# Two-layer graph network with top-2 expert routing and a stepped feed-forward

A Trainium2 kernel in raw Bass, and a series of changes to it. Each change is traced through the code, then its result is given.

`graph_block` multiplies 26 row tiles of node features by the adjacency matrix in eight panels of three tiles and a ninth panel of two tiles. Each panel streams 13 chunks of two pieces: the Scalar engine rounds a piece into `hi`, the Vector engine subtracts to get `lo`, and the Tensor engine accumulates three matmuls per piece and column half in `acc`. The epilogue of a panel runs inside the chunk loop of the next: `evict`, `turn_back`, `add_s`, `scale`, `add_to_x`, layer-norm statistics and `normalise`. With `route`, the panel after that also computes gate scores, the two best experts, their weights and slots, and scatters them to a table. Counting semaphores order everything, with waits written as multiples of the panel number `p`, and some counters start at one panel's worth.

## The inputs

The reference program's inputs, by name, type and shape:

~~~text
x: float32 [3327, 256]
adj: float32 [3327, 3327]
L0_gnn_W: float32 [256, 256]
L0_ffn_Wg: float32 [8, 256]
L0_ffn_bg: float32 [8]
L0_ffn_W1: float32 [8, 1024, 256]
L0_ffn_b1: float32 [8, 1024]
L0_ffn_W2: float32 [8, 256, 1024]
L0_ffn_b2: float32 [8, 256]
L1_gnn_W: float32 [256, 256]
L1_gnn_b: float32 [256]
L1_ffn_ln_w: float32 [256]
L1_ffn_ln_b: float32 [256]
L1_ffn_W: float32 [256, 256]
L1_ffn_b: float32 [256]
~~~

## The kernel

This version passes the check below. Parts that the changes do not touch are left out, as marked.

~~~python
from contextlib import ExitStack
import concourse.bass as bass
from concourse import mybir
F32 = mybir.dt.float32
F32R = mybir.dt.float32r
U32 = mybir.dt.uint32
I32 = mybir.dt.int32
ALU = mybir.AluOpType
ACT = mybir.ActivationFunctionType
AX = mybir.AxisListType
P = 128
N = 3327
NT = (N + P - 1) // P
NPAD = NT * P
LAST = N - (NT - 1) * P
D = 256
KD = D // P
E = 8
H = 1024
HB = H // P
LN_EPS = 1e-5
STEPS = 30
PT = 3
PANEL = PT * P
PANELS = NT // PT
LT = NT - PANELS * PT
LPANEL = LT * P
CT = 2
CHUNKS = NT // CT
CW = CT * PANEL
LCW = CT * LPANEL
TW = 256
REG = ((N + TW - 1) // TW + 1) * TW
TILES = (2 * N + E * (TW - 1)) // TW
SLOTS = E * REG + (TILES + 1) * TW
ROWS = NPAD + TW
KMAX = (N + TW - 1) // TW
INITP = SLOTS // (2 * TW)
# ... lines 39 to 64 left out
class Chain:
    def __init__(self, eng, sem, passed=None):
        self.eng, self.sem, self.n, self.passed = eng, sem, 0, passed
    def __call__(self, ins):
# ... lines 69 to 72 left out
        else:
            wait_apart(self.eng, self.sem, self.n, self.passed)
def wait_apart(eng, sem, value, passed):
    eng.wait_ge(sem, value)
    eng.sem_inc(passed, 1)
def tensors(nc, stack):
    def sb(name, shape, dt=F32):
        return stack.enter_context(nc.sbuf_tensor(name, shape, dt))
    def ps(name, shape, dt=F32):
        return stack.enter_context(nc.psum_tensor(name, shape, dt))
    return sb, ps
def semaphores(nc, stack, tag):
    held = []
    def clear():
        nc.clear_and_free_semaphores(held)
        nc.all_engine_barrier()
    stack.callback(clear)
    def sem(name):
        held.append(nc.alloc_semaphore(f"{tag}_{name}"))
        return held[-1]
    return sem
# ... lines 94 to 99 left out
        def _(pool):
            pool.memset(g.ident[:], 0.0)
            pool.memset(g.ones[:], 1.0)
            pool.memset(g.negones[:], -1.0)
            pool.memset(g.mhalf[:], -0.5).then_inc(filled, 1)
            pool.wait_ge(filled, 1)
            pool.affine_select(out=g.ident[:], in_=g.ident[:], compare_op=ALU.not_equal, fill=1.0, base=0,
                               pattern=[[-1, P]], channel_multiplier=1)
            pool.affine_select(out=g.before[:], in_=g.ones[:], compare_op=ALU.is_gt, fill=0.0, base=0,
                               pattern=[[1, P]], channel_multiplier=-1)
            pool.affine_select(out=g.valid[:], in_=g.ones[:], compare_op=ALU.is_ge, fill=0.0, base=LAST - 1,
                               pattern=[[0, P]], channel_multiplier=-1).then_inc(filled, 1)
            pool.wait_ge(filled, 2)
def support_block(nc, g, x_in, w0, adjt, adjl, sp_, route):
    with ExitStack() as ctx:
# ... lines 115 to 148 left out
        GROUPS = [(0, 4), (4, 8), (8, CHUNKS)]
# ... lines 150 to 152 left out
        def _(sp):
            sp.dma_start(g.x[:], x_in.rearrange("(t p) d -> p t d", p=P)).then_inc(x_loaded, 16)
            sp.dma_start(w[:], w0.rearrange("(k p) n -> p k n", p=P)).then_inc(w_loaded, 16)
            with sp.Fori(0, PANELS) as p:
                for c in range(CHUNKS):
                    if c in (a for a, _ in GROUPS):
                        sp.wait_ge(chunks_used, p * 3 + group_of[c] + 1)
                    sp.dma_start(ring[:, c, :], adjt[bass.ds((p * CHUNKS + c) * P, P), :]).then_inc(chunk_loaded[c], 16)
            for c in range(CHUNKS):
                if c in (a for a, _ in GROUPS):
# ... lines 163 to 172 left out
        def _(dve):
# ... lines 174 to 191 left out
            with dve.Fori(0, PANELS) as p:
                for k, (a, b) in enumerate(GROUPS):
# ... lines 194 to 197 left out
                    blocks = ring[:, a:b, :].rearrange("p c (q i) -> p i (c q)", i=PANEL)
                    dve.tensor_reduce(part[:, k, :], blocks, AX.X, ALU.add).then_inc(chunks_used, 1)
                dve.wait_ge(chunks_used, p * 3 + 6)
                dve.tensor_reduce(colsum[:, bass.ds(p * PANEL, PANEL)], part[:].rearrange("p k i -> p i k"),
                                  AX.X, ALU.add).then_inc(colsum_done, 1)
            dve.wait_ge(colsum_done, PANELS + 1)
            for k, (a, b) in enumerate(GROUPS):
                for c in range(a, b):
                    dve.wait_ge(chunk_loaded[c], PANELS * 16 + 16)
                blocks = ring[:, a:b, 0:LCW].rearrange("p c (q i) -> p i c q", i=LPANEL)
                dve.tensor_reduce(part[:, k, 0:LPANEL], blocks, AX.XY, ALU.add).then_inc(chunks_used, 1)
            dve.wait_ge(chunks_used, PANELS * 3 + 6)
            dve.tensor_reduce(colsum[:, PANELS * PANEL:NPAD], part[:, :, 0:LPANEL].rearrange("p k i -> p i k"),
# ... lines 211 to 236 left out
        def _(act):
            act.wait_ge(norm_done, 1)
            for t in range(NT + 1):
                if t < NT:
                    if t >= 2:
                        act.wait_ge(tr_done, t - 1)
                    act.activation(xn[:, t % 2, :], g.x[:, t, :], ACT.Identity, bias=negshift[:, t:t + 1],
                                   scale=rstd[:, t:t + 1]).then_inc(xn_done, 1)
                    act.wait_ge(tr_done, t + 1)
                    if t >= 2:
                        act.wait_ge(mm_done, t - 1)
                    act.activation(xnT[:, t % 2], psT[t % 2][:], ACT.Copy).then_inc(xnT_done, 1)
                if t >= 1:
                    act.wait_ge(mm_done, t)
                    act.activation(sp_[:, t - 1, :], psS[(t - 1) % 2][:], ACT.Copy).then_inc(sup_done, 1)
        @block.tensor
        def _(pe):
            pe.wait_ge(w_loaded, 16)
            for t in range(NT):
# ... lines 256 to 264 left out
                for k in range(KD):
                    last = pe.matmul(psS[t % 2][:], xnT[:, t % 2, k, :], w[:, k, :], start=(k == 0), stop=(k == KD - 1))
                last.then_inc(mm_done, 1)
            pe.wait_ge(colsum_done, PANELS + 2)
            for t in range(NT):
                last = pe.matmul(psD[:, t:t + 1], colsum[:, t * P:(t + 1) * P], g.ones[:, 0:1], start=True, stop=True)
            last.then_inc(deg_mm, 1)
def graph_block(nc, g, tag, adjt, adjl, s_row, dinv, column_scale, relu, hn, route=None):
    with ExitStack() as ctx:
        sb, ps = tensors(nc, ctx)
        sem = semaphores(nc, ctx, tag)
        SPLITS = 4
        sh = sb(f"{tag}_sh", [P, NT, D], F32R)
        sl = sb(f"{tag}_sl", [P, NT, D], F32R)
        raw = sb(f"{tag}_raw", [P, CHUNKS, CW])
        hi = sb(f"{tag}_hi", [P, SPLITS, PANEL], F32R)
        lo = sb(f"{tag}_lo", [P, SPLITS, PANEL], F32R)
        out_t = sb(f"{tag}_out_t", [P, KD, PANEL])
        dscale = sb(f"{tag}_dscale", [P, PT])
        plus_s = sb(f"{tag}_plus_s", [P, PT, D])
        delta = sb(f"{tag}_delta", [P, PT, D])
        stats = sb(f"{tag}_stats", [P, PT, 6])
        mv = sb(f"{tag}_mv", [P, PT, 2])
        veps = sb(f"{tag}_veps", [P, PT])
        rstd = sb(f"{tag}_rstd", [P, PT])
        mr = sb(f"{tag}_mr", [P, PT])
# ... lines 291 to 323 left out
        LINKS = 12 + 3 + 1 + PT + 1 + 4
        block = ctx.enter_context(nc.Block())
        def run(eng, panel, finish):
            for p in range(2):
                panel(p, p)
            with eng.Fori(0, (PANELS - 2) // 2) as i:
                for m in (2, 3):
                    panel(i * 2 + m, m)
            panel(PANELS, PANELS)
            finish(PANELS + 1, PANELS + 1)
            if route:
                finish(PANELS + 2, PANELS + 2)
        def width(m):
            return PANEL if m < PANELS else LPANEL
        def split_slot(m, j):
            return (m * NT + j) % SPLITS
        def rows(p, m):
            n = PT if m <= PANELS else LT
            first = (p - 1) * PT
            return n, (slice(first, first + n) if isinstance(p, int) else bass.ds(first, n))
        def routed(m):
            return 0 if m < 2 else PT if m <= PANELS + 1 else LT
        @block.sync
        def _(sp):
            def store(p, m):
                n = routed(m)
                if not route or not n:
                    return
                first = (p - 2) * PT
                tiles = slice(first, first + n) if isinstance(p, int) else bass.ds(first, n)
                rows_of = slice(first * P, (first + n) * P) if isinstance(p, int) else bass.ds(first * P, n * P)
                sp.wait_ge(hn_done, p - 1)
                for to, rows_ in ((route.xn_rows, hn[:, m % 2, 0:n, :]), (route.x_rows, g.x[:, tiles, :])):
                    sp.dma_start(to[rows_of, :].rearrange("(t p) d -> p t d", p=P), rows_).then_inc(stored, 16)
            def finish(p, m):
                store(p, m)
                if route and m == PANELS + 2:
                    sp.wait_ge(stored, 32 * (PANELS + 2))
            def panel(p, m):
                for c in range(CHUNKS):
                    if c == 4:
                        store(p, m)
                    if m >= 1:
                        sp.wait_ge(lo_done, p * NT + ((c + 1) * CT - NT))
                    if m < PANELS:
                        row = (p * CHUNKS + c) * P
                        src = adjt[row:row + P, :] if isinstance(p, int) else adjt[bass.ds(row, P), :]
                    else:
                        src = adjl[c * P:(c + 1) * P, :]
                    sp.dma_start(raw[:, c, 0:CT * width(m)], src).then_inc(chunk_loaded[c], 16)
            run(sp, panel, finish)
        @block.scalar
        def _(act):
            if route:
                for counted, by in ((hback, 1), (gate_done, 1), (slots_done, 1), (slots_used, 1), (stored, 32)):
                    act.sem_inc(counted, by)
            def round_s(c):
                act.wait_ge(s_done, c + 1)
                act.activation(sh[:, c * CT:(c + 1) * CT, :], s_row[:, c * CT:(c + 1) * CT, :],
                               ACT.Copy).then_inc(sh_done, 1)
            def evict(p, m):
                act.wait_ge(mm_done, p * NT)
                if m >= 2:
                    act.wait_ge(tr_done, p - 1)
                w = width(m - 1)
                for d in range(KD):
                    last = act.activation(out_t[:, d, 0:w], acc[(m - 1) % 2][d][:, 0:w], ACT.Copy)
                last.then_inc(evicted, 1)
            def scale(p, m):
                n, _ = rows(p, m)
                act.wait_ge(add_done, p)
                act.wait_ge(dscale_done, p)
                if m >= 2:
                    act.wait_ge(x_done, p - 1)
                for t in range(n):
                    last = act.activation(delta[:, t, :], plus_s[:, t, :], ACT.Relu if relu else ACT.Copy,
                                          scale=dscale[:, t:t + 1])
                last.then_inc(act_done, 1)
            def normalise(p, m):
                n, _ = rows(p, m)
                first = (p - 1) * PT
                act.wait_ge(shift_done, p)
                if route and m >= 2:
                    act.wait_ge(stored, (p - 1) * 32)
                    act.wait_ge(hback, p - 1)
                for t in range(n):
                    tile = slice(first + t, first + t + 1) if isinstance(p, int) else bass.ds(first + t, 1)
                    to = hn[:, (m - 1) % 2, t:t + 1, :] if route else hn[:, tile, :]
                    last = act.activation(to, g.x[:, tile, :], ACT.Identity, scale=rstd[:, t:t + 1],
                                          bias=shift[:, t:t + 1])
                last.then_inc(hn_done, 1)
            def copy_turned(p, m):
                n = routed(m)
                act.wait_ge(hback, p)
                act.wait_ge(gate_done, p - 1)
                act.activation(hT[:, 0:n, :], psT[:, 0:n, D:2 * D], ACT.Copy).then_inc(hT_done, 1)
            def exponent(p, m):
                n = routed(m)
                act.wait_ge(exp_in, p - 1)
                act.activation(ex[:, 0:n], diff[:, 0:n], ACT.Exp).then_inc(exp_out, 1)
            def panel(p, m):
                if m == 0:
                    round_s(0)
                for c in range(CHUNKS):
                    w = width(m)
                    act.wait_ge(chunk_loaded[c], p * 16 + 16)
                    for q in range(CT):
                        j = c * CT + q
                        if m * NT + j >= SPLITS:
                            act.wait_ge(mm_done, p * NT + (j + 1 - SPLITS))
                        act.activation(hi[:, split_slot(m, j), 0:w], raw[:, c, q * w:(q + 1) * w],
                                       ACT.Copy).then_inc(hi_done, 1)
                    if m == 0 and c + 1 < CHUNKS:
                        round_s(c + 1)
                    if m >= 1 and c == 1:
                        evict(p, m)
                    if m >= 1 and c == 7:
                        scale(p, m)
                    if route and m >= 2 and c == 2:
                        copy_turned(p, m)
                    if route and m >= 2 and c == 9:
                        exponent(p, m)
                    if m >= 1 and c == CHUNKS - 1:
                        normalise(p, m)
            def finish(p, m):
                if m == PANELS + 1:
                    evict(p, m)
                if route:
                    copy_turned(p, m)
                if m == PANELS + 1:
                    scale(p, m)
                    normalise(p, m)
                if route:
                    exponent(p, m)
            run(act, panel, finish)
        @block.vector
        def _(dve):
            def scale_s(c):
                for t in range(c * CT, (c + 1) * CT):
                    if column_scale is None:
                        last = dve.tensor_scalar(s_row[:, t, :], s_row[:, t, :], dinv[:, t:t + 1], None, ALU.mult)
                    else:
                        last = dve.scalar_tensor_tensor(out=s_row[:, t, :], in0=s_row[:, t, :], scalar=dinv[:, t:t + 1],
                                                        in1=column_scale[:], op0=ALU.mult, op1=ALU.mult)
                last.then_inc(s_done, 1)
            def rest_of_s(c):
                tiles = slice(c * CT, (c + 1) * CT)
                dve.wait_ge(sh_done, c + 1)
                dve.tensor_tensor(sl[:, tiles, :], s_row[:, tiles, :], sh[:, tiles, :].bitcast(F32),
                                  ALU.subtract).then_inc(sl_done, 1)
            def add_s(p, m):
                n, tiles = rows(p, m)
                if m >= 2:
                    dve.wait_ge(act_done, p - 1)
                dve.tensor_copy(dscale[:, 0:n], dinv[:, tiles]).then_inc(dscale_done, 1)
                dve.wait_ge(tr_done, p)
                if m == 1:
                    dve.wait_ge(s_done, CHUNKS)
                dve.tensor_tensor(plus_s[:, 0:n, :], psT[:, 0:n, 0:D], s_row[:, tiles, :], ALU.add).then_inc(add_done, 1)
            def add_to_x(p, m):
                n, tiles = rows(p, m)
                dve.wait_ge(act_done, p)
                dve.tensor_tensor(g.x[:, tiles, :], g.x[:, tiles, :], delta[:, 0:n, :], ALU.add).then_inc(x_done, 1)
            def statistics(p, m):
                n, tiles = rows(p, m)
                first = (p - 1) * PT
                if m >= 2:
                    dve.wait_ge(aggr_done, p - 1)
                wait_apart(dve, x_done, p, passed)
                for t in range(n):
                    x = g.x[:, first + t, :] if isinstance(p, int) else g.x[:, bass.ds(first + t, 1), :]
                    last = dve.bn_stats(stats[:, t, :], x)
                last.then_inc(st_done, 1)
            def aggregate(p, m):
                n, _ = rows(p, m)
                if m >= 2:
                    dve.wait_ge(shift_done, p - 1)
                wait_apart(dve, st_done, p, passed)
                for t in range(n):
                    last = dve.bn_aggr(mv[:, t, :], stats[:, t, :])
                last.then_inc(aggr_done, 1)
            def chain_from(p, k):
                c = Chain(dve, dchain, passed)
                c.n = (p - 2) * LINKS + k
                return c
            def best_scores(p, m, k):
                n = routed(m)
                bc = [P, n, E]
                chain = chain_from(p, k * 6)
                s = (sc, sc2)[k]
                if k == 0:
                    wait_apart(dve, gate_done, p, passed)
                    wait_apart(dve, slots_used, p - 1, passed)
                    chain(dve.tensor_copy(sc[:, 0:n, :], psR[:, 0, 0:n * E].rearrange("p (t e) -> p t e", e=E)))
                else:
                    chain(dve.scalar_tensor_tensor(out=sc2[:, 0:n, :], in0=hot[0][:, 0:n, :], scalar=-3.0e38,
                                                   in1=sc[:, 0:n, :], op0=ALU.mult, op1=ALU.add))
                chain(dve.tensor_reduce(best[k][:, 0:n], s[:, 0:n, :], AX.X, ALU.max))
                chain(dve.tensor_tensor(work[0][:, 0:n, :], s[:, 0:n, :],
                                        best[k][:, 0:n].unsqueeze(2).broadcast_to(bc), ALU.is_equal))
            def best_expert(p, m, k):
                n = routed(m)
                bc = [P, n, E]
                chain = chain_from(p, k * 6 + 3)
                revb = route.rev[:].unsqueeze(1).broadcast_to(bc)
                chain(dve.tensor_tensor(work[1][:, 0:n, :], work[0][:, 0:n, :], revb, ALU.mult))
                chain(dve.tensor_reduce(first_one[k][:, 0:n], work[1][:, 0:n, :], AX.X, ALU.max))
                chain(dve.tensor_tensor(hot[k][:, 0:n, :], revb,
                                        first_one[k][:, 0:n].unsqueeze(2).broadcast_to(bc), ALU.is_equal))
            def choose(p, m):
                n = routed(m)
                dve.tensor_tensor(diff[:, 0:n], best[1][:, 0:n], best[0][:, 0:n], ALU.subtract).then_inc(exp_in, 1)
                last = dve.tensor_tensor(chosen[:, 0:n, :], hot[0][:, 0:n, :], hot[1][:, 0:n, :], ALU.add)
                if m == PANELS + 2:
                    chain_from(p, 12)(last)
                    last = dve.tensor_scalar(chosen[:, n - 1, :], chosen[:, n - 1, :], g.valid[:, 0:1], None, ALU.mult)
                last.then_inc(chosen_done, 1)
            def count(p, m):
                n = routed(m)
                chain = chain_from(p, 12 + (m == PANELS + 2))
                free = route.free
                wait_apart(dve, rank_done, p - 1, passed)
                chain(dve.tensor_copy(free[:, 0, :], free[:, PT, :]))
                for t in range(n):
                    chain(dve.tensor_tensor(free[:, t + 1, :], free[:, t, :], psR[:, 2, t * E:(t + 1) * E], ALU.add))
            def weigh(p, m):
                n = routed(m)
                first = (p - 2) * PT
                tiles = slice(first, first + n) if isinstance(p, int) else bass.ds(first, n)
                chain = chain_from(p, 13 + n + (m == PANELS + 2))
                wait_apart(dve, exp_out, p - 1, passed)
                chain(dve.tensor_scalar(ex1[:, 0:n], ex[:, 0:n], 1.0, None, ALU.add))
                chain(dve.reciprocal(prob[0][:, 0:n], ex1[:, 0:n]))
                chain(dve.tensor_tensor(prob[1][:, 0:n], ex[:, 0:n], prob[0][:, 0:n], ALU.mult))
                for k in range(2):
                    dve.tensor_copy(meta[:, k, 0:n, 0], route.token[:, tiles])
                    dve.tensor_copy(meta[:, k, 0:n, 1].bitcast(F32), prob[k][:, 0:n])
            def give_slots(p, m):
                n = routed(m)
                chain = chain_from(p, 16 + n + (m == PANELS + 2))
                chain(dve.tensor_tensor(pos[:, 0:n, :], route.free[:, 0:n, :],
                                        psR[:, 1, 0:n * E].rearrange("p (t e) -> p t e", e=E), ALU.add))
                for k in range(2):
                    last = dve.tensor_tensor(work[k][:, 0:n, :], hot[k][:, 0:n, :], pos[:, 0:n, :], ALU.mult)
                    last.then_inc(dchain, 1)
                chain.n = chain.n + 2
                wait_apart(dve, dchain, chain.n, passed)
                for k in range(2):
                    last = dve.tensor_reduce(slot_f[k][:, 0:n], work[k][:, 0:n, :], AX.X, ALU.add)
                    last.then_inc(dchain, 1)
                chain.n = chain.n + 2
                wait_apart(dve, dchain, chain.n, passed)
                for k in range(2):
                    last = dve.tensor_copy(slot[k][:, 0:n], slot_f[k][:, 0:n])
                last.then_inc(slots_done, 1)
            def schedule():
                chain = chain_from(PANELS + 2, LINKS + 1 + LT - PT)
# ... lines 581 to 605 left out
                                               op0=ALU.mult, op1=ALU.add))
                dve.tensor_copy(route.sched[:, 0, :], rowf[2][0:1, :])
                dve.tensor_copy(route.sched[:, 1, :], rowf[3][0:1, :])
            def panel(p, m):
                if m == 0:
                    scale_s(0)
                    scale_s(1)
                    rest_of_s(0)
                for c in range(CHUNKS):
                    w = width(m)
                    for q in range(CT):
                        j = c * CT + q
                        b = split_slot(m, j)
                        dve.wait_ge(hi_done, p * NT + (j + 1))
                        dve.tensor_tensor(lo[:, b, 0:w], raw[:, c, q * w:(q + 1) * w], hi[:, b, 0:w].bitcast(F32),
                                          ALU.subtract).then_inc(lo_done, 1)
                    if m == 0 and c + 2 < CHUNKS:
                        scale_s(c + 2)
                    if m == 0 and c + 1 < CHUNKS:
                        rest_of_s(c + 1)
                    if m >= 1:
                        stage = {5: add_s, 9: add_to_x, 10: statistics, 11: aggregate}.get(c)
                        if stage:
                            stage(p, m)
                    if route and m >= 2:
                        if c in (5, 7):
                            best_scores(p, m, (c - 5) // 2)
                        if c in (6, 8):
                            best_expert(p, m, (c - 6) // 2)
                        stage = {8: choose, 10: count, 11: weigh, 12: give_slots}.get(c)
                        if stage:
                            stage(p, m)
            def finish(p, m):
                if m == PANELS + 1:
                    add_s(p, m)
                    add_to_x(p, m)
                    statistics(p, m)
                    aggregate(p, m)
                if route:
                    for k in range(2):
                        best_scores(p, m, k)
                        best_expert(p, m, k)
                    choose(p, m)
                    count(p, m)
                    weigh(p, m)
                    give_slots(p, m)
                if m == PANELS + 2:
                    schedule()
            run(dve, panel, finish)
        @block.gpsimd
        def _(pool):
            def scale_and_shift(p, m):
                n, _ = rows(p, m)
                wait_apart(pool, aggr_done, p, passed)
                pool.tensor_scalar(veps[:, 0:n], mv[:, 0:n, 1], 1.0, LN_EPS, ALU.mult, ALU.add).then_inc(eps_done, 1)
                if m >= 2:
                    pool.wait_ge(hn_done, p - 1)
                pool.wait_ge(eps_done, p)
                pool.tensor_tensor(rstd[:, 0:n], veps[:, 0:n], g.mhalf[:, 0:n], ALU.pow).then_inc(rstd_done, 1)
                pool.wait_ge(rstd_done, p)
                pool.tensor_tensor(mr[:, 0:n], mv[:, 0:n, 0], rstd[:, 0:n], ALU.mult).then_inc(mr_done, 1)
                wait_apart(pool, mr_done, p, passed)
                pool.tensor_scalar(shift[:, 0:n], mr[:, 0:n], -1.0, 0.0, ALU.mult, ALU.add).then_inc(shift_done, 1)
            def scatter(p, m):
                n = routed(m)
                wait_apart(pool, slots_done, p, passed)
                for t in range(n):
                    rows_ = LAST if m == PANELS + 2 and t == n - 1 else P
                    for k in range(2):
                        pool.indirect_dma_start(route.table,
                                                bass.IndirectOffsetOnAxis(ap=slot[k][0:rows_, t:t + 1], axis=0),
                                                meta[0:rows_, k, t, :], None).then_inc(scattered, 16)
                if m < PANELS + 2:
                    pool.wait_ge(scattered, (p - 1) * (2 * PT * 16))
                    pool.sem_inc(slots_used, 1)
            def panel(p, m):
                if 1 <= m <= PANELS + 1:
                    scale_and_shift(p, m)
                if route and m >= 2:
                    scatter(p, m)
                if route and m == PANELS + 2:
                    pool.wait_ge(scattered, 2 * NT * 16)
            run(pool, panel, panel)
        @block.tensor
        def _(pe):
            def turn_back(p, m):
                n, _ = rows(p, m)
                pe.wait_ge(evicted, p)
                if m >= 2:
                    pe.wait_ge(add_done, p - 1)
                    if route:
                        pe.wait_ge(hT_done, p - 1)
                for t in range(n):
                    for d in range(KD):
                        last = pe.transpose(psT[:, t, d * P:(d + 1) * P], out_t[:, d, t * P:(t + 1) * P], g.ident[:])
                last.then_inc(tr_done, 1)
            def turn_normed(p, m):
                pe.wait_ge(hn_done, p - 1)
                pe.wait_ge(add_done, p - 1)
                for t in range(routed(m)):
                    for k in range(KD):
                        last = pe.transpose(psT[:, t, D + k * P:D + (k + 1) * P], hn[:, m % 2, t, k * P:(k + 1) * P],
                                            g.ident[:])
                last.then_inc(hback, 1)
            def gate(p, m):
                pe.wait_ge(hT_done, p - 1)
                pe.wait_ge(slots_done, p - 1)
                for t in range(routed(m)):
                    to = psR[:, 0, t * E:(t + 1) * E]
                    for k in range(KD):
                        pe.matmul(to, hT[:, t, k * P:(k + 1) * P], route.wg_sb[:, k, :], start=(k == 0), stop=False)
                    last = pe.matmul(to, g.ones[0:1, :], route.bg_sb[0:1, :], start=False, stop=True)
                last.then_inc(gate_done, 1)
            def rank(p, m):
                n = routed(m)
                flat = chosen[:, 0:n, :].rearrange("p t e -> p (t e)")
                pe.wait_ge(chosen_done, p - 1)
                pe.matmul(psR[:, 1, 0:n * E], g.before[:], flat, start=True, stop=True)
                pe.matmul(psR[:, 2, 0:n * E], g.ones[:], flat, start=True, stop=True).then_inc(rank_done, 1)
            def finish(p, m):
                if m == PANELS + 1:
                    if route:
                        turn_normed(p, m)
                    turn_back(p, m)
                elif route:
                    turn_normed(p, m)
                if route:
                    gate(p, m)
                    rank(p, m)
            def panel(p, m):
                w = width(m)
                for c in range(CHUNKS):
                    if m >= 2 and c == 0:
                        pe.wait_ge(evicted, p - 1)
                    if m == 0:
                        pe.wait_ge(sl_done, c + 1)
                    for j in range(c * CT, (c + 1) * CT):
                        pe.wait_ge(lo_done, p * NT + (j + 1))
                        b = split_slot(m, j)
                        for d in range(KD):
                            fs = slice(d * P, (d + 1) * P)
                            for k, (s, a) in enumerate(((sh, hi), (sh, lo), (sl, hi))):
                                last = pe.matmul(acc[m % 2][d][:, 0:w], s[:, j, fs], a[:, b, 0:w],
                                                 start=(j == 0 and k == 0), stop=(j == NT - 1 and k == 2))
                        last.then_inc(mm_done, 1)
                    if route and m >= 2 and c == 0:
                        turn_normed(p, m)
                    if m >= 1 and c == 3:
                        turn_back(p, m)
                    if route and m >= 2 and c == 3:
                        gate(p, m)
                    if route and m >= 2 and c == 8:
                        rank(p, m)
            run(pe, panel, finish)
def experts_block(nc, g, wall, b1, b2, xn_rows, x_rows, table, sched):
    with ExitStack() as ctx:
        sb, ps = tensors(nc, ctx)
        sem = semaphores(nc, ctx, "moe")
        HALF = TW // P
        W1 = KD * H
        WA = 2 * W1
        CHW = 512
        NCH = WA // CHW
        POOL_CH = (3, 7)
# ... lines 770 to 810 left out
        DCH = NCH - len(POOL_CH)
# ... lines 812 to 829 left out
        def _(sp):
# ... lines 831 to 834 left out
            def ahead(t, b, weights=True, small=True, metas=True):
                o = 1 - b
                if weights:
                    sp.wait_ge(wl_done, t * DCH + 2 * DCH)
                    wait_apart(sp, wlp_done, t * len(POOL_CH) + 2 * len(POOL_CH), passed)
                    load_weights(sp, t + 3, o)
                if metas:
                    sp.wait_ge(issued, t + 2)
                    wait_apart(sp, copied, t + 2, passed)
                    load_meta(sp, t + 3, o)
                if small:
                    sp.wait_ge(relu_done, t * HB + 2 * HB)
                    wait_apart(sp, yb_done, t + 3, passed)
                    load_small(sp, t + 2, b)
            ahead(-1, 1, small=False)
# ... lines 850 to 855 left out
        def _(pool):
# ... lines 857 to 861 left out
            def gather(t, b, use):
                wait_apart(pool, meta_loaded[b], use * 16 + 16, passed)
                for h in range(HALF):
                    pool.indirect_dma_start(xg[:, b, h, :], None, xn_rows,
# ... lines 866 to 877 left out
            def step(t, i, b, ahead=True):
# ... lines 879 to 887 left out
                pool.wait_ge(y_done, t + 3)
                wait_apart(pool, added[o], i * 32 + (32 if b == 0 else 64), passed)
                for h in range(HALF):
                    pool.indirect_dma_start(x_rows, bass.IndirectOffsetOnAxis(ap=meta2[:, b, h, 0:1], axis=0),
# ... lines 892 to 899 left out
        def split_high(act, c, b):
            cols = slice(c * CHW, (c + 1) * CHW)
            act.activation(wh[:, b, cols], wraw[:, b, cols], ACT.Copy).then_inc(wh_done, 1)
        @block.scalar
        def _(act):
# ... lines 905 to 907 left out
            act.wait_ge(turned, 1)
            act.activation(xh[:], psX[:], ACT.Copy).then_inc(xh_done, 1)
            def step(t, i, b, ahead=True):
                o = 1 - b
# ... lines 912 to 923 left out
                if ahead:
                    act.wait_ge(turned, t + 2)
                    act.wait_ge(l1_done, t * HB + HB)
                    act.activation(xh[:], psX[:], ACT.Copy).then_inc(xh_done, 1)
                act.wait_ge(yb_done, t + 3)
                act.wait_ge(added[b], i * 32 + 32)
# ... lines 930 to 938 left out
        def _(dve):
# ... lines 940 to 943 left out
            def split_low(c, b):
                cols = slice(c * CHW, (c + 1) * CHW)
                dve.tensor_tensor(wl[:, b, cols], wraw[:, b, cols], wh[:, b, cols].bitcast(F32),
                                  ALU.subtract).then_inc(wl_done, 1)
            for c in range(NCH):
                if c not in POOL_CH:
                    dve.wait_ge(wh_done, c + 1)
                    split_low(c, 0)
            dve.wait_ge(xh_done, 1)
            dve.tensor_tensor(xl[:], psX[:], xh[:].bitcast(F32), ALU.subtract).then_inc(xl_done, 1)
            dve.wait_ge(meta_loaded[0], 16)
            dve.tensor_copy(meta2[:, 0], meta[:, 0]).then_inc(copied, 1)
            def step(t, i, b, ahead=True):
                o = 1 - b
                for k in range(pairs):
# ... lines 959 to 968 left out
                    dve.tensor_tensor(hl[:, blocks, :], hr[:, blocks, :], hh[:, blocks, :].bitcast(F32),
                                      ALU.subtract).then_inc(hl_done, 1)
                if ahead:
                    dve.wait_ge(xh_done, t + 2)
                    dve.tensor_tensor(xl[:], psX[:], xh[:].bitcast(F32), ALU.subtract).then_inc(xl_done, 1)
                    dve.wait_ge(meta_loaded[o], i * 16 + (16 if b == 0 else 32))
                    dve.wait_ge(added[o], i * 32 + (32 if b == 0 else 64))
# ... lines 976 to 1030 left out
def standardise_block(nc, g, x_rows, w1, b1, sp_, rb):
    with ExitStack() as ctx:
# ... lines 1033 to 1064 left out
        FIRST = NT // 2
        @block.sync
        def _(sp):
            rows = x_rows[0:NPAD, :].rearrange("(t p) d -> p t d", p=P)
            sp.dma_start(g.x[:, 0:FIRST, :], rows[:, 0:FIRST, :]).then_inc(x_loaded[0], 16)
            sp.dma_start(g.x[:, FIRST:NT, :], rows[:, FIRST:NT, :]).then_inc(x_loaded[1], 16)
            sp.dma_start(w[:], w1.rearrange("(k p) n -> p k n", p=P)).then_inc(w_loaded, 16)
            sp.dma_start(b[:], b1).then_inc(w_loaded, 16)
        @block.vector
        def _(dve):
# ... lines 1075 to 1089 left out
            for t in range(NT):
                dve.tensor_tensor(sp_[:, t, :], sp_[:, t, :], mean[:], ALU.subtract).then_inc(zc_done, 1)
            dve.wait_ge(var_mm, NT)
            for k in range(KD):
# ... lines 1094 to 1104 left out
        def _(pool):
            chain = Chain(pool, pchain)
            pool.wait_ge(stats_done, 1)
            chain(pool.tensor_tensor(rstd[:], veps[:], g.mhalf[:, 0:NT], ALU.pow))
            chain(pool.tensor_tensor(shift[:], mv[:, :, 0], rstd[:], ALU.mult))
            pool.tensor_scalar(negshift[:], shift[:], -1.0, 0.0, ALU.mult, ALU.add).then_inc(norm_done, 1)
            pool.wait_ge(var_done, 1)
            pool.tensor_tensor(std[:], var[:], half[:], ALU.pow).then_inc(root_done, 1)
        @block.scalar
        def _(act):
            act.wait_ge(norm_done, 1)
            for t in range(NT + 1):
                if t < NT:
# ... lines 1118 to 1122 left out
                    if t >= 2:
                        act.wait_ge(mm_done, t - 1)
                    act.activation(xnT[:, t % 2], psT[t % 2][:], ACT.Copy).then_inc(xnT_done, 1)
                if t >= 1:
                    act.wait_ge(mm_done, t)
                    act.activation(sp_[:, t - 1, :], psZ[(t - 1) % 2][:], ACT.Copy).then_inc(z_done, 1)
            for t in range(NT):
                act.wait_ge(zc_done, t + 1)
# ... lines 1131 to 1138 left out
        def _(pe):
            pe.wait_ge(w_loaded, 32)
            for t in range(NT):
# ... lines 1142 to 1152 left out
                for k in range(KD):
                    pe.matmul(psZ[t % 2][:], xnT[:, t % 2, k, :], w[:, k, :], start=(k == 0), stop=False)
                pe.matmul(psZ[t % 2][:], g.ones[0:1, :], b[0:1, :], start=False, stop=True).then_inc(mm_done, 1)
            column_sum(pe, NT - 1).then_inc(sum_done, 1)
            for t in range(NT):
# ... lines 1158 to 1167 left out
def steps_block(nc, g, wt_in, lw_in, lb_in, b_in, h0, out):
    with ExitStack() as ctx:
        sb, ps = tensors(nc, ctx)
        sem = semaphores(nc, ctx, "ffn")
        Q = 2
        G = NT // Q
        W = Q * D
        BODY = 4
        R = 4
# ... lines 1177 to 1209 left out
        ALL = STEPS * G
        END = (STEPS + 1) * G
        LOW, MM, TANH, U, SILU, STATS, NORM = 1, 3, 4, 4, 5, 6, 8
        block = ctx.enter_context(nc.Block())
        def run(eng, slot):
            for n in range(2 * G):
                slot(n, n, lambda k: k // 2)
            with eng.Fori(0, (STEPS - 2) // BODY) as i:
                for k in range(BODY * G):
                    slot(i * (BODY * G) + (2 * G + k), 2 * G + k, lambda m: i * (BODY * G // 2) + m // 2)
            for n in range(STEPS * G, END + NORM):
                slot(n, n, lambda k: k // 2)
        def tiles(m):
            return slice(m % G * Q, m % G * Q + Q)
        def chained(m, lag):
            return 0 <= m - lag < ALL
        def split(m):
            return m % 2 == 1
# ... lines 1228 to 1231 left out
        def _(sp):
            sp.dma_start(wt[:], wt_in.rearrange("(k p) n -> p k n", p=P)).then_inc(loaded, 16)
            sp.dma_start(lw[:], lw_in).then_inc(loaded, 16)
            sp.dma_start(lb[:], lb_in).then_inc(loaded, 16)
            sp.dma_start(bias[:], b_in).then_inc(loaded, 16)
            for k in range(G):
                sp.wait_ge(summed, k + 1)
                rows = out[k * Q * P:(k + 1) * Q * P, :] if k < G - 1 else out[k * Q * P:k * Q * P + P, :]
                n = Q if k < G - 1 else 1
                sp.dma_start(rows.rearrange("(q p) d -> p q d", p=P), vn[:, k * Q:k * Q + n, :]).then_inc(stored, 16)
            sp.dma_start(out[(NT - 1) * P:N, :], vn[0:LAST, NT - 1, :]).then_inc(stored, 16)
            sp.wait_ge(stored, (G + 1) * 16)
# ... lines 1244 to 1374 left out
        def _(pool):
            def slot(n, m, half):
                if chained(m, STATS):
                    q = tiles(m - STATS)
                    wait_apart(pool, aggr_done, n - STATS + 1, passed)
                    pool.tensor_scalar(veps[:, q], mv[:, q, 1], 1.0, LN_EPS, ALU.mult, ALU.add).then_inc(eps_done, 1)
                    pool.wait_ge(eps_done, n - STATS + 1)
                    pool.tensor_tensor(rstd[:, q], veps[:, q], g.mhalf[:, 0:Q], ALU.pow).then_inc(rstd_done, 1)
                if chained(m, NORM):
                    wait_apart(pool, shift_done, n - NORM + 1, passed)
                    for q in range(Q):
                        t = (m - NORM) % G * Q + q
                        last = pool.tensor_scalar(vn[:, t, :], vn[:, t, :], rstd[:, t:t + 1], shift[:, t:t + 1],
                                                  ALU.mult, ALU.add)
                    last.then_inc(vn_done, 1)
            run(pool, slot)
def two_layer_graph_network(nc, x, adjt, adjl, w0, wg, bg, wall, eb1, eb2, w1, b1, ffw, lw, lb, fb, out):
    xn_rows = nc.dram_tensor("xn_rows", (ROWS, D), F32, kind="Internal").ap()
    x_rows = nc.dram_tensor("x_rows", (ROWS, D), F32, kind="Internal").ap()
    table = nc.dram_tensor("slot_table", (SLOTS, 2), U32, kind="Internal").ap()
# ... lines 1395 to 1414 left out
def kernel(x, adj, L0_gnn_W, L0_ffn_Wg, L0_ffn_bg, L0_ffn_W1, L0_ffn_b1, L0_ffn_W2, L0_ffn_b2, L1_gnn_W, L1_gnn_b,
# ... lines 1416 to 1439 left out
    aps = {k: nc.dram_tensor(f"in_{k}", a.shape, mybir.dt.from_np(a.dtype), kind="ExternalInput").ap()
           for k, a in arrays.items()}
    out = nc.dram_tensor("out", (N, D), F32, kind="ExternalOutput").ap()
# ... lines 1443 to 1446 left out
~~~

## The check

Each version is built for the chip and then run in the instruction-level simulator with its race detector on. The run must end, and the outputs must be finite and agree with the reference within bounds. A version can fail by a data race (a PSUM bank conflict among them), a semaphore race, a deadlock, NaN or inf, wrong values, a read of memory that it has not written, or a refusal by the build. The simulator fills memory that was never written with NaN and refuses most reads of bytes that still belong to an earlier tile.

## Change 1, to the kernel above

~~~diff
--- before.py
+++ after.py
@@ -399,19 +399,20 @@
                     last = act.activation(delta[:, t, :], plus_s[:, t, :], ACT.Relu if relu else ACT.Copy,
                                           scale=dscale[:, t:t + 1])
                 last.then_inc(act_done, 1)
-            def normalise(p, m):
+            def normalise(p, m, part=range(PT)):
                 n, _ = rows(p, m)
                 first = (p - 1) * PT
                 act.wait_ge(shift_done, p)
                 if route and m >= 2:
                     act.wait_ge(stored, (p - 1) * 32)
                     act.wait_ge(hback, p - 1)
-                for t in range(n):
+                for t in part[0:n]:
                     tile = slice(first + t, first + t + 1) if isinstance(p, int) else bass.ds(first + t, 1)
                     to = hn[:, (m - 1) % 2, t:t + 1, :] if route else hn[:, tile, :]
                     last = act.activation(to, g.x[:, tile, :], ACT.Identity, scale=rstd[:, t:t + 1],
                                           bias=shift[:, t:t + 1])
-                last.then_inc(hn_done, 1)
+                if t == n - 1:
+                    last.then_inc(hn_done, 1)
             def copy_turned(p, m):
                 n = routed(m)
                 act.wait_ge(hback, p)
@@ -437,14 +438,14 @@
                         round_s(c + 1)
                     if m >= 1 and c == 1:
                         evict(p, m)
-                    if m >= 1 and c == 7:
+                    if m >= 1 and c == 5:
                         scale(p, m)
                     if route and m >= 2 and c == 2:
                         copy_turned(p, m)
                     if route and m >= 2 and c == 9:
                         exponent(p, m)
-                    if m >= 1 and c == CHUNKS - 1:
-                        normalise(p, m)
+                    if m >= 1 and c in (11, 12):
+                        normalise(p, m, (range(2), range(2, PT))[c - 11])
             def finish(p, m):
                 if m == PANELS + 1:
                     evict(p, m)
@@ -624,7 +625,7 @@
                     if m == 0 and c + 1 < CHUNKS:
                         rest_of_s(c + 1)
                     if m >= 1:
-                        stage = {5: add_s, 9: add_to_x, 10: statistics, 11: aggregate}.get(c)
+                        stage = {4: add_s, 6: add_to_x, 7: statistics, 8: aggregate}.get(c)
                         if stage:
                             stage(p, m)
                     if route and m >= 2:
@@ -748,13 +749,13 @@
                                 last = pe.matmul(acc[m % 2][d][:, 0:w], s[:, j, fs], a[:, b, 0:w],
                                                  start=(j == 0 and k == 0), stop=(j == NT - 1 and k == 2))
                         last.then_inc(mm_done, 1)
-                    if route and m >= 2 and c == 0:
+                    if route and m >= 2 and c == 1:
                         turn_normed(p, m)
                     if m >= 1 and c == 3:
                         turn_back(p, m)
                     if route and m >= 2 and c == 3:
                         gate(p, m)
-                    if route and m >= 2 and c == 8:
+                    if route and m >= 2 and c == 9:
                         rank(p, m)
             run(pe, panel, finish)
 def experts_block(nc, g, wall, b1, b2, xn_rows, x_rows, table, sched):
~~~

The change runs `scale`, `add_s`, `add_to_x`, `statistics` and `aggregate` at earlier chunks and `turn_normed` and `rank` one chunk later, and it splits `normalise` into two calls. Two things are to be checked: whether `hn_done` rises exactly once per panel, after the panel's last tile, and whether the waits of `scale`, `copy_turned` and `count` at their chunks close no cycle through `hi_done`, `lo_done` and `mm_done`.

In `panel`, n is PT = 3 for every m from 1 to 8. Chunk 11 passes `range(2)`, writes tiles 0 and 1 and ends with t = 1. Chunk 12 passes `range(2, PT)`, writes tile 2 and meets `t == n - 1`. In `finish`, n is 2 and the default range gives t = 0, 1, which also ends on n - 1. `hn_done` therefore rises once per panel, on the last tile's activation.

A `hi` piece j waits for `mm_done` of piece j - 4. `copy_turned` at chunk 2 needs `turn_normed`, which follows matmul pieces 2 and 3, fed from chunk 1. `scale` at chunk 5 has 12 `hi` pieces behind it. `add_s` at chunk 4 needs 10 of them and `turn_back`, which stands behind 8 pieces, `evict` (chunk 1) and `copy_turned` (chunk 2).

`count` at chunk 10 needs `rank`, which stands behind 20 pieces and `choose` at chunk 8. `normalise` at chunk 11 needs `aggregate` at chunk 8. Every wait points at work issued ahead of it, so no circle forms.

Verdict: it passes the check.

Result: the version passed the check.

## Change 2, on top of change 1

~~~diff
--- before.py
+++ after.py
@@ -406,7 +406,7 @@
                 if route and m >= 2:
                     act.wait_ge(stored, (p - 1) * 32)
                     act.wait_ge(hback, p - 1)
-                for t in part[0:n]:
+                for t in range(n):
                     tile = slice(first + t, first + t + 1) if isinstance(p, int) else bass.ds(first + t, 1)
                     to = hn[:, (m - 1) % 2, t:t + 1, :] if route else hn[:, tile, :]
                     last = act.activation(to, g.x[:, tile, :], ACT.Identity, scale=rstd[:, t:t + 1],
@@ -629,10 +629,10 @@
                         if stage:
                             stage(p, m)
                     if route and m >= 2:
+                        if c in (4, 6):
+                            best_scores(p, m, (c - 4) // 2)
                         if c in (5, 7):
-                            best_scores(p, m, (c - 5) // 2)
-                        if c in (6, 8):
-                            best_expert(p, m, (c - 6) // 2)
+                            best_expert(p, m, (c - 5) // 2)
                         stage = {8: choose, 10: count, 11: weigh, 12: give_slots}.get(c)
                         if stage:
                             stage(p, m)
~~~

The change makes `normalise` loop over `range(n)` in place of `part[0:n]`, and runs `best_scores` and `best_expert` one chunk earlier. Two things are to be checked: whether `best_scores` at chunk 4 can receive `gate_done` and `slots_used` without a cycle of waits, and whether the two calls of `normalise` in a panel together raise `hn_done` exactly once, after the last tile is written.

`gate` runs on the Tensor engine after matmul piece 7 and raises `gate_done`, which starts at 1, to p in panel p. It needs `hT_done` from Scalar chunk 2 and `slots_done` p - 1 from the previous panel or, in panel 2, from the prologue. `slots_used` also starts at 1 and reaches p - 1 in `scatter` of the previous panel. Vector has issued ten `lo` pieces before `best_scores` at chunk 4, so the matmuls ahead of `gate` are fed and no circle forms.

`panel` still calls `normalise` at chunks 11 and 12. With `for t in range(n)` both calls write tiles 0, 1 and 2 of the same `hn` half. In panel 1, the second call's `shift_done` wait is already met. The last Scalar wait between them is `mm_done` 26 + 22 = 48 for piece 25. That traces back to the `hi` write of piece 21 in chunk 10, ahead of the first call. The second write of tile 0 is therefore unordered with the first.

Both values are equal, yet the unordered overlap is itself a data race. Moreover, `t == n - 1` also holds in both calls, so `hn_done` gains two per panel and panel 3's wait for 2 passes on panel 1's increments, a second fault met later.

Verdict: it fails with a data race.

Result: the version failed with a data race.

~~~text
RaceCondition: Single-core race (core 0)
WRITE(rt_hn) without proper synchronization with prior op WRITE(rt_hn) which is Activation instruction #147, but this WRITE is only synchronized with Activation instructions through #144.
Prior Instruction I-1449 : ACT Activation wait:S[g0_shift]>=1 out=[dt.float32@rt_hn_set:[[1536, 128], [1, 256]]] in=[dt.float32@x_set:[[6656, 128], [1, 256]], dt.float32@g0_shift_set:[[3, 128], [1, 1]], dt.float32@g0_rstd_set:[[3, 128], [1, 1]], 0] func=ActivationFunctionType.Identity 
Current Instruction I-1458 : ACT Activation wait:S[g0_shift]>=1 out=[dt.float32@rt_hn_set:[[1536, 128], [1, 256]]] in=[dt.float32@x_set:[[6656, 128], [1, 256]], dt.float32@g0_shift_set:[[3, 128], [1, 1]], dt.float32@g0_rstd_set:[[3, 128], [1, 1]], 0] func=ActivationFunctionType.Identity 
~~~

## Change 3, to the kernel above

~~~diff
--- before.py
+++ after.py
@@ -411,7 +411,8 @@
                     to = hn[:, (m - 1) % 2, t:t + 1, :] if route else hn[:, tile, :]
                     last = act.activation(to, g.x[:, tile, :], ACT.Identity, scale=rstd[:, t:t + 1],
                                           bias=shift[:, t:t + 1])
-                last.then_inc(hn_done, 1)
+                if t == n - 1:
+                    last.then_inc(hn_done, 1)
             def copy_turned(p, m):
                 n = routed(m)
                 act.wait_ge(hback, p)
@@ -437,7 +438,7 @@
                         round_s(c + 1)
                     if m >= 1 and c == 1:
                         evict(p, m)
-                    if m >= 1 and c == 7:
+                    if m >= 1 and c == 5:
                         scale(p, m)
                     if route and m >= 2 and c == 2:
                         copy_turned(p, m)
@@ -748,7 +749,7 @@
                                 last = pe.matmul(acc[m % 2][d][:, 0:w], s[:, j, fs], a[:, b, 0:w],
                                                  start=(j == 0 and k == 0), stop=(j == NT - 1 and k == 2))
                         last.then_inc(mm_done, 1)
-                    if route and m >= 2 and c == 0:
+                    if route and m >= 2 and c == 1:
                         turn_normed(p, m)
                     if m >= 1 and c == 3:
                         turn_back(p, m)
~~~

The change puts the `hn_done` increment under `t == n - 1`, issues `scale` at chunk 5, and moves `turn_normed` on the Tensor engine to chunk 1. Two things are to be checked: whether `add_s` at chunk 5 can raise `add_done` while `scale` waits at the same chunk, and whether `turn_normed` can raise `hback` while `copy_turned` waits for it at chunk 2.

At `scale` in chunk 5, Scalar has written `hi` pieces 0 to 11. Vector's `add_s` at chunk 5 follows `lo` pieces 10 and 11, which wait for `hi_done` up to 26p + 12, so those are met. It then waits for `act_done` p - 1 from the previous panel and `tr_done` p. `turn_back` follows matmul piece 7 and needs `evicted` p from Scalar chunk 1 and `hT_done` p - 1 from chunk 2. All of that precedes `scale`, so `add_done` reaches p.

`turn_normed` now follows matmul pieces 2 and 3, which need `lo_done` 26p + 4 and hence the pieces Scalar wrote in chunk 1. It waits for `hn_done` p - 1 and `add_done` p - 1, both from the previous panel. It raises `hback`, which starts at 1, to p. The pieces of chunk 2 ahead of `copy_turned` need `mm_done` 26p + 1 and 26p + 2, given earlier on the Tensor engine.

The loop in `normalise` is `for t in range(n)` and ends on t = n - 1, so the test always holds and `hn_done` still rises once per call.

Verdict: it passes the check.

Result: the version passed the check.
